# A change to a kernel

A Trainium2 kernel in raw Bass. Each change is traced through the code before it is run; then its result is given, and at the end why.

## The inputs

The reference program's inputs, by name, type and shape:

~~~text
x: float32 [4, 128, 64, 64]
L0_conv_g_w: float32 [64, 128]
L0_conv_g_b: float32 [64]
L0_conv_theta_w: float32 [64, 128]
L0_conv_theta_b: float32 [64]
L0_conv_phi_w: float32 [64, 128]
L0_conv_phi_b: float32 [64]
L0_conv_W_w: float32 [128, 64]
L0_conv_W_b: float32 [128]
L1_conv_Wq: float32 [128, 128]
L1_conv_bq: float32 [128]
L1_conv_Wk: float32 [128, 128]
L1_conv_bk: float32 [128]
L1_conv_Wv: float32 [128, 128]
L1_conv_bv: float32 [128]
~~~

## The kernel

This version passes the check below. Parts that the changes do not touch are left out, as marked.

~~~python
from contextlib import ExitStack
import concourse.bass as bass
from concourse import mybir
ALU = mybir.AluOpType
ACT = mybir.ActivationFunctionType
AX = mybir.AxisListType
F32 = mybir.dt.float32
F32R = mybir.dt.float32r
P = 128
QB = 512
KT = 128
TPG = 2
GC = TPG * QB
SUB = QB // P
P_BUFS = 8
LAG = 3
BATCH = 2
BATCH_AT = 1
PIECES_AT = [[3 if s in three else 2 if s < 14 else 0 for s in range(16)]
             for three in ((7, 8, 11, 13), (7, 8, 10, 12))]
TURN_PIECES_AT = [2] * 14 + [0, 0]
TAKE_AT = 3
FOLD_AT = 1
DEN_AT = 5
RDEN_AT = 8
OUT_AT = 10
FINISH_AT = (11, 9)
PHI_AT, G_AT = 9, 11
K_AT, V_AT = 11, 11
NEXT_Q_AT = 14
Q_LO_AT = 5
DIAG_AT = 14
ROW_AT = 15
K_LO_AT = 12
V_LO_AT = 14
HALVED = (1, 3, 5, 9, 11, 13)
class Step:
    def __init__(self, layer, b, i, i_known, prev, nxt, more, blocks, pieces_per_block):
        self.layer, self.b, self.i, self.prev, self.nxt = layer, b, i, prev, nxt
        self.parity = i_known % 2
        self.g = b * (2 * blocks) + layer * blocks + i
        self.nth = b * blocks + i
        self.turn = nxt == 1 and layer == 0
        self.ends = self.turn or nxt is None
        self.pieces = (self.g + 1) * pieces_per_block
        self.next_q = None
        if i_known < blocks - 2:
            self.next_q = (layer, b, i + 2)
        elif more and layer == 1:
            self.next_q = (0, b + 1, i_known + 2 - blocks)
        elif i_known == blocks - 2 and layer == 0:
            self.next_q = (1, b, 0)
        self.kv = layer == 0 and i_known > 0
        self.phi_g = layer == 1 and more
def build(nc, x, wT_theta, b_theta, wT_phi, b_phi, wT_g, b_g, wT_out, b_out,
          wT_q, b_q, w_k, b_k, wT_v, b_v, ident, out):
    B, C, N = x.shape
    IC = wT_theta.shape[1]
    assert C == P and 2 * IC == P and N % (2 * QB) == 0
    BLOCKS = N // QB
    TILES = N // KT
    GROUPS = TILES // TPG
    PIECES = SUB * BLOCKS
    assert all(GROUPS == len(a) and sum(a) == PIECES for a in PIECES_AT) and PIECES == sum(TURN_PIECES_AT) + SUB
    assert BLOCKS == 8 and LAG == 3
    ADDS = GROUPS - 1
    TPC = QB // KT
    SCALES = (1.0, float(C) ** -0.5)
    CONSTS = 20
    pieces = [(t, c) for c in range(BLOCKS) for t in range(SUB)]
    last_pieces = pieces[-SUB:]
    with ExitStack() as ctx:
        def sb(name, shape, dt=F32):
            return ctx.enter_context(nc.sbuf_tensor(name, shape, dt))
        def sem(name):
            return ctx.enter_context(nc.semaphore(name))
        mid = nc.dram_tensor("mid", [B, C, N], F32, kind="Internal").ap()
        scores = ctx.enter_context(nc.psum_tensor("scores", [P, 2, GC], F32))
        rough = ctx.enter_context(nc.psum_tensor("rough", [P, GC], F32))
        acc_out = ctx.enter_context(nc.psum_tensor("acc_out", [P, 2, QB], F32))
# ... lines 81 to 86 left out
        v_vals = sb("v_vals", [P, N])
        v_hi = sb("v_hi", [P, BLOCKS, TPG * KT], F32R)
        v_lo = sb("v_lo", [P, BLOCKS, TPG * KT], F32R)
        p_hi = sb("p_hi", [P, 2, GC], F32R)
        p_lo = sb("p_lo", [P, 2, GC], F32R)
        mid_new = sb("mid_new", [P, 2, QB])
        x_kv = sb("x_kv", [P, QB])
# ... lines 94 to 99 left out
        probs = sb("probs", [P, P_BUFS, GC])
        diag = sb("diag", [P, 2, QB], F32R)
        piece_max = sb("piece_max", [P, SUB, BLOCKS])
        sums = sb("sums", [P, 2, GC])
        shift_rows = sb("shift_rows", [P, 2, QB])
        total = sb("total", [P, QB])
# ... lines 106 to 121 left out
        TH_B, PHI_B, OUT_B, Q_B, K_B, V_B, K_S = (vec[:, i:i + 1] for i in range(7))
        g_bias = sb("g_bias", [P, 2])
        def first_image(c):
            return probs[:, 0:4].rearrange("p a (h c) -> p (a h) c", c=QB)[:, c]
        s_const = sem("s_const")
        s_set = sem("s_set")
# ... lines 128 to 140 left out
        s_p_lo = sem("s_p_lo")
        s_settled = {nc.gpsimd: sem("s_settled_pool"), nc.sync: sem("s_settled_sp")}
        s_rough = sem("s_rough")
        s_reduced = sem("s_reduced")
        s_qmax = sem("s_qmax")
        s_diag = sem("s_diag")
        s_row = sem("s_row")
        s_row_sb = sem("s_row_sb")
        s_shifted = sem("s_shifted")
        s_scores = sem("s_scores")
        s_whole = sem("s_whole")
        s_plus = sem("s_plus")
        s_used = sem("s_used")
        s_y = sem("s_y")
        s_fold = sem("s_fold")
        s_den = sem("s_den")
        s_rcol = sem("s_rcol")
        s_rparts = sem("s_rparts")
        s_rdiag = sem("s_rdiag")
        s_rden = sem("s_rden")
        s_wy = sem("s_wy")
        s_norm = sem("s_norm")
        s_done = sem("s_done")
        s_mid = sem("s_mid")
        s_stored = sem("s_stored")
        def cols(t, i, n=QB):
            return t[:, bass.ds(i * n, n)] if not isinstance(i, int) else t[:, i * n:(i + 1) * n]
        def image(t, b):
            return t[b] if isinstance(b, int) else t[bass.ds(b, 1)].rearrange("a c n -> (a c) n")
        def settle(eng):
            eng.sem_inc(s_settled[eng], 1)
        def rd(ap):
            return ap.bitcast(F32)
        def run_layer(eng, b, layer, prev, more, block):
            def step(i, i_known):
                nxt = layer if i_known < BLOCKS - 1 else (1 if layer == 0 else 0 if more else None)
                st = Step(layer, b, i, i_known, layer if i_known else prev, nxt, more,
                          BLOCKS, PIECES)
                block(st)
            step(0, 0)
            with eng.Fori(0, 2) as j:
                step(2 * j + 1, 1)
                step(2 * j + 2, 2)
            for i in range(5, BLOCKS):
                step(i, i)
        def run_all(eng, turn, block):
            run_layer(eng, 0, 0, None, True, block)
            with eng.Fori(0, B - 1) as b:
                turn(b)
                run_layer(eng, b, 1, None, True, block)
                run_layer(eng, b + 1, 0, 1, True, block)
            turn(B - 1)
            run_layer(eng, B - 1, 1, None, False, block)
        def added(g, s):
            return g * ADDS + max(s, 1) + P_BUFS
        def whole_of(g, s):
            return g * GROUPS + s + 3
        def probs_free(eng, g, s):
            eng.wait_ge(s_used, g * GROUPS + s + 1)
            eng.wait_ge(s_plus, added(g, s - P_BUFS) if s >= P_BUFS else g * ADDS + s + 1)
        def shifted(nth, s):
            return nth * GROUPS + s + 1
        def fold(eng, g, parity):
            eng.wait_ge(s_plus, added(g, GROUPS - 1))
            eng.wait_ge(s_den, g + 1)
            eng.tensor_tensor(total[:], sums[:, parity, 0:QB], sums[:, parity, QB:GC],
                              ALU.add).then_inc(s_fold, 1)
        def add(eng, layer, g, parity, s):
            if s == 0:
                return
            eng.wait_ge(s_whole, whole_of(g, s))
            if s == 1:
                eng.tensor_tensor(sums[:, parity], probs[:, 0], probs[:, 1], ALU.add).then_inc(s_plus, 1)
                return
            eng.wait_ge(s_plus, added(g, s - 1))
            eng.tensor_tensor(sums[:, parity], sums[:, parity], probs[:, s % P_BUFS],
                              ALU.add).then_inc(s_plus, 1)
        def halved(nth, s):
            return nth * len(HALVED) + HALVED.index(s) + 1
        def before(st):
            nth = st.nth - 1
            return st.prev, st.g - 1, nth, 1 - st.parity
        def end_of_layer0(b):
            return 0, b * (2 * BLOCKS) + BLOCKS - 1, b * BLOCKS + BLOCKS - 1, 1
        def two_banks(m):
            return cols(rough, m % 2)
        four_banks = (rough[:, 0:QB], rough[:, QB:GC], acc_out[:, 0], acc_out[:, 1])
        block = ctx.enter_context(nc.Block())
        @block.sync
        def _(sp):
            for h in range(2):
                sp.dma_start(probs[:, 2 * h:2 * h + 2].rearrange("p a c -> p (a c)"),
                             x[0][:, h * (N // 2):(h + 1) * (N // 2)]).then_inc(s_x0, 16)
            sp.wait_ge(s_set, 2)
# ... lines 235 to 244 left out
            def load_q(g, layer, b, i):
                sp.wait_ge(p_q, g)
                if layer == 1:
                    sp.wait_ge(s_mid, (b * BLOCKS + i) * 16 + 48)
                settle(sp)
                sp.dma_start(x_q[:], cols(image((x, mid)[layer], b), i)).then_inc(s_xq, 16)
            def load_residual(g, layer, b, i):
                sp.wait_ge(s_done, g + 2)
                settle(sp)
                sp.dma_start(x_res[:], cols(image((x, mid)[layer], b), i)).then_inc(s_xres, 16)
            def store_mid(b, i, parity):
                settle(sp)
                sp.dma_start(cols(image(mid, b), i), mid_new[:, parity]).then_inc(s_mid, 16)
            def store_out(b, i):
                settle(sp)
                sp.dma_start(cols(image(out, b), i), result[:]).then_inc(s_stored, 16)
# ... lines 261 to 277 left out
            def turn(b):
                _, g, _, parity = end_of_layer0(b)
                load_q(g + 2, 1, b, 1)
                sp.wait_ge(s_done, g + 3)
                store_mid(b, BLOCKS - 1, parity)
# ... lines 283 to 291 left out
        def _(pe):
            mm = nc.tensor.matmul
            def project(place, w, src, done):
                mm(place, w[:], src, start=True, stop=True).then_inc(done, 1)
            def project_keys(place, w, src, done):
                width = w.shape[1]
                for k in range(TPC):
                    last = mm(place[:, k * width:(k + 1) * width], src[:, k * KT:(k + 1) * KT], w[:],
                              start=True, stop=True)
                last.then_inc(done, 1)
            def next_queries(g, layer, place):
                pe.wait_ge(s_xq, 16 * g + 16)
                project(place, (wt_theta, wt_q)[layer], x_q[:], p_q)
            def rough_piece(layer, parity, piece, place):
                t, c = piece
                keys = (phi_a, k_hi)[layer]
                mm(place, qry_a[:, parity, t * P:(t + 1) * P], cols(keys, c), start=True, stop=True).then_inc(s_rough, 1)
            def shift_row(g, parity):
                pe.wait_ge(s_diag, g + 1)
                pe.wait_ge(s_done, g + 1)
                mm(acc_out[:, parity], ones_r[:], diag[:, parity], start=True, stop=True).then_inc(s_row, 1)
            def score_group(layer, prev, g, nth, last_nth, parity, s):
                if layer == 1 and s >= 2:
                    pe.wait_ge(s_shifted, shifted(nth, s - 2))
                elif s < 2 and prev == 1:
                    pe.wait_ge(s_shifted, shifted(last_nth, GROUPS + s - 2))
                else:
                    pe.wait_ge(s_whole, whole_of(g, s - 2))
                qa, qb = qry_a[:, parity], qry_b[:, parity]
                for h in range(TPG):
                    k = slice((s * TPG + h) * KT, (s * TPG + h + 1) * KT)
                    place = scores[:, s % 2, h * QB:(h + 1) * QB]
                    if layer == 0:
                        mm(place, phi_a[:, k], qa, start=True, stop=False)
                        if s == 0 and h == 0:
                            pe.wait_ge(s_row_sb, g + 1)
                        last = mm(place, phi_b[:, k], qb, start=False, stop=True)
                    else:
                        mm(place, k_hi[:, k], qa, start=True, stop=False)
                        mm(place, k_lo[:, k], qa, start=False, stop=False)
                        if s == 0 and h == 0:
                            pe.wait_ge(l_q, g + 1)
                        last = mm(place, k_hi[:, k], qb, start=False, stop=True)
                last.then_inc(s_scores, 1)
            def halved_values(b, g, nth, parity, s):
                pe.wait_ge(s_p_lo, halved(nth, s))
                pe.wait_ge(l_v, (b + 1) * BLOCKS)
                n = HALVED.index(s) % 2
                for h in range(TPG):
                    hi = v_hi[:, s // TPG, h * KT:(h + 1) * KT]
                    lo = v_lo[:, s // TPG, h * KT:(h + 1) * KT]
                    at = slice(h * QB, (h + 1) * QB)
                    mm(acc_out[:, parity], hi, p_hi[:, n, at], start=False, stop=False)
                    mm(acc_out[:, parity], hi, p_lo[:, n, at], start=False, stop=False)
                    last = mm(acc_out[:, parity], lo, p_hi[:, n, at], start=False, stop=False)
                last.then_inc(s_used, 1)
            def value_batch(g, parity, first):
                if first == 0:
                    pe.wait_ge(s_done, g + 1)
                    pe.wait_ge(s_row_sb, g + 1)
                for s in range(first, first + BATCH):
                    pe.wait_ge(s_whole, whole_of(g, s))
                    for h in range(TPG):
                        p = probs[:, s % P_BUFS, h * QB:(h + 1) * QB]
                        last = mm(acc_out[h * IC:(h + 1) * IC, parity], cols(g_vals, s * TPG + h, IC), p,
                                  start=s == 0, stop=s == GROUPS - 1)
                    last.then_inc(s_used, 1)
            def value_group(b, g, nth, parity, s):
                if s in HALVED:
                    halved_values(b, g, nth, parity, s)
                    return
                if s == 0:
                    pe.wait_ge(s_done, g + 1)
                    pe.wait_ge(s_row_sb, g + 1)
                pe.wait_ge(s_whole, whole_of(g, s))
                for h in range(TPG):
                    tile = s * TPG + h
                    p = probs[:, s % P_BUFS, h * QB:(h + 1) * QB]
                    last = mm(acc_out[:, parity], cols(v_vals, tile, KT), p,
                              start=tile == 0, stop=tile == TILES - 1)
                last.then_inc(s_used, 1)
            def values(st, s):
                if s < LAG and st.prev == 1:
                    value_group(st.b if st.layer == 1 else st.b - 1, st.g - 1, st.nth - 1, 1 - st.parity,
                                GROUPS + s - LAG)
                if s == BATCH_AT and st.prev == 0:
                    value_batch(st.g - 1, 1 - st.parity, GROUPS - BATCH)
                if s >= LAG and st.layer == 1:
                    value_group(st.b, st.g, st.nth, st.parity, s - LAG)
                if s > BATCH and s % BATCH == BATCH_AT and st.layer == 0:
                    value_batch(st.g, st.parity, s - BATCH - BATCH_AT)
            def denominators(g, parity):
                pe.wait_ge(s_y, g + 1)
                pe.wait_ge(s_fold, g + 1)
                for t in range(SUB):
                    last = mm(acc_out[:, parity, 2 * t:2 * t + 2], total[:, t * P:(t + 1) * P], ones[:, 0:2],
                              start=True, stop=True)
                last.then_inc(s_den, 1)
            def reciprocal_rows(g, parity):
                pe.wait_ge(s_rdiag, 2 * g + 2)
                mm(acc_out[:, parity], ones_r[:], rdiag[:, 0], start=True, stop=False)
                mm(acc_out[:, parity], ones_r[:], rdiag[:, 1], start=False, stop=True).then_inc(s_rden, 1)
            def out_projection(g, parity):
                pe.wait_ge(s_norm, g + 1)
                mm(acc_out[:, parity], wt_out[:], o_sb[:], start=True, stop=True).then_inc(s_wy, 1)
            pe.wait_ge(s_const, 16 * CONSTS)
            pe.wait_ge(s_set, 4)
            mm(rough[:, 0:2], wk[:], ones[:, 0:2], start=True, stop=True)
            mm(rough[:, QB:QB + 2], wt_out[:], g_bias[:], start=True, stop=True).then_inc(s_small, 1)
            pe.wait_ge(s_x0, 32)
            pe.wait_ge(s_vec, 2)
            next_queries(0, 0, rough[:, 0:QB])
            def first_pieces(c):
                if c == 0:
                    pe.wait_ge(h_q, 1)
                pe.wait_ge(l_phi, c + 2)
                for m in range(c * SUB, (c + 1) * SUB):
                    if m >= SUB:
                        pe.wait_ge(s_reduced, m - SUB + 2)
                    rough_piece(0, 0, pieces[m], four_banks[m % SUB])
# ... lines 412 to 425 left out
            def block_program(st):
# ... lines 427 to 493 left out
                if st.ends:
# ... lines 495 to 499 left out
                    if st.turn:
                        pe.wait_ge(s_whole, whole_of(st.g, GROUPS - 1))
                        next_queries(st.g + 2, 1, scores[:, 1, 0:QB])
                    denominators(st.g, st.parity)
# ... lines 504 to 506 left out
            def turn(b):
                _, g, nth, parity = end_of_layer0(b)
                pe.wait_ge(s_done, g + 3)
                pe.wait_ge(s_k_hi, nth + 1)
                pe.wait_ge(s_reduced, (g + 2) * PIECES - SUB + 1)
                for t, piece in enumerate(last_pieces):
                    rough_piece(1, 1 - parity, piece, four_banks[t])
                project_keys(scores[:, 1, QB:GC], wt_v, mid_new[:, parity], p_v)
            run_all(pe, turn, block_program)
        @block.scalar
        def _(act):
            def copy(dst, src, bias=None, scale=1.0):
                if bias is None:
                    return nc.scalar.activation(dst, src, ACT.Copy)
                return nc.scalar.activation(dst, src, ACT.Identity, bias=bias, scale=scale)
            def scaled(dst, src, scale):
                return nc.scalar.activation(dst, src[:], ACT.Copy, scale=scale)
            def take_q_whole(g, layer, src):
                act.wait_ge(p_q, g + 1)
                if not (isinstance(g, int) and g == 0):
                    act.wait_ge(l_q, g)
                copy(q_whole[:], src, (TH_B, Q_B)[layer])
            def take_q_hi(layer, parity, src):
                copy(qry_a[:, parity], src, (TH_B, Q_B)[layer]).then_inc(h_q, 1)
            def take_phi(n, c, src):
                act.wait_ge(p_phi, n + 1)
                act.wait_ge(l_phi, n + 1)
                copy(whole[0:IC], src[0:IC], PHI_B[0:IC])
                copy(cols(phi_b, c)[IC:P], src[IC:P], PHI_B[IC:P])
                copy(cols(phi_a, c), src, PHI_B).then_inc(h_phi, 1)
            def take_g(n, c, src):
                act.wait_ge(p_g, n + 1)
                copy(cols(g_vals, c, TPC * IC), src[:, 0:TPC * IC]).then_inc(h_g, 1)
            def make_k(n, c, src):
                act.wait_ge(l_k, n + 1)
                copy(cols(k_hi, c), src, K_B, K_S).then_inc(s_k_hi, 1)
                copy(whole[:], src, K_B, K_S).then_inc(h_k, 1)
            def take_v(n, c, src):
                act.wait_ge(p_v, n + 1)
                copy(v_hi[:, bass.ds(c, 1)] if not isinstance(c, int) else v_hi[:, c:c + 1],
                     src[:, TPG * KT:].unsqueeze(1))
                copy(cols(v_vals, c), src).then_inc(h_v, 1)
            def shift_to_row(layer, g, parity):
                act.wait_ge(s_row, g + 1)
                if layer == 0:
                    act.wait_ge(l_q, g + 1)
                    copy(qry_b[0:IC, parity], acc_out[0:IC, parity]).then_inc(s_row_sb, 1)
                else:
                    copy(shift_rows[:, parity], acc_out[:, parity]).then_inc(s_row_sb, 1)
            def reciprocal_diag(g, part):
                act.wait_ge(s_rparts, 2 * g + part + 1)
                for t in range(SUB):
                    last = scaled(rdiag[:, part, t * P:(t + 1) * P], idt, rd(rparts[:, part, t:t + 1]))
                last.then_inc(s_rdiag, 1)
            def take_output(g, parity):
                act.wait_ge(s_used, (g + 1) * GROUPS + P_BUFS)
                act.wait_ge(s_done, g + 2)
                copy(o_sb[:], acc_out[:, parity]).then_inc(s_y, 1)
            def probs_shifted(g, nth, s):
                act.wait_ge(s_shifted, shifted(nth, s))
                if s in HALVED:
                    n = HALVED.index(s)
                    act.wait_ge(s_used, g * GROUPS + HALVED[n - 2] + 1 + P_BUFS - (GROUPS if n < 2 else 0))
                    nc.scalar.activation(p_hi[:, n % 2], probs[:, s % P_BUFS], ACT.Exp, scale=SCALES[1])
                nc.scalar.activation(probs[:, s % P_BUFS], probs[:, s % P_BUFS], ACT.Exp,
                                     scale=SCALES[1]).then_inc(s_whole, 1)
            def probs_direct(g, s):
                act.wait_ge(s_scores, g * GROUPS + s + 1)
                probs_free(act, g, s)
                nc.scalar.activation(probs[:, s % P_BUFS], scores[:, s % 2], ACT.Exp,
                                     scale=SCALES[0]).then_inc(s_whole, 1)
            act.wait_ge(s_const, 16 * CONSTS)
            act.wait_ge(s_vec, 2)
            take_q_whole(0, 0, rough[:, 0:QB])
            take_q_hi(0, 0, rough[:, 0:QB])
            for c in range(BLOCKS):
                take_phi(c, c, scores[:, c % 2, 0:QB])
                take_g(c, c, scores[:, c % 2, QB:GC])
            shift_to_row(0, 0, 0)
            take_q_whole(1, 0, rough[:, 0:QB])
            take_q_hi(0, 1, rough[:, 0:QB])
            def block_program(st):
                free_bank = acc_out[:, 1 - st.parity]
                for s in range(GROUPS):
                    if s == GROUPS - 1 and st.next_q:
                        take_q_whole(st.g + 2, st.next_q[0], two_banks(1))
                    if s == ROW_AT and st.nxt is not None and not st.turn:
                        shift_to_row(st.nxt, st.g + 1, 1 - st.parity)
                    if s == TAKE_AT and st.prev is not None:
                        layer, g, _, parity = before(st)
                        take_output(g, parity)
                    if s == 0 and st.layer == 1 and st.prev is None:
                        shift_to_row(1, st.g, st.parity)
                    if st.layer == 0:
                        probs_direct(st.g, s)
                    if s == GROUPS - 1 and st.next_q:
                        act.wait_ge(s_scores, (st.g + 1) * GROUPS)
                        take_q_hi(st.next_q[0], st.parity, two_banks(1))
                    if st.layer == 1:
                        probs_shifted(st.g, st.nth, s)
                    if s in (DEN_AT + 1, DEN_AT + 2) and st.prev is not None:
                        reciprocal_diag(st.g - 1, s - DEN_AT - 1)
                    if st.phi_g:
                        n = (st.b + 1) * BLOCKS + st.i
                        if s == PHI_AT + 1:
                            act.wait_ge(l_k, (st.b + 1) * BLOCKS + 1)
                            take_phi(n, st.i, free_bank)
                        if s == G_AT + 1:
                            take_g(n, st.i, free_bank)
                    if st.kv:
                        n, c = st.nth - 1, st.i - 1
                        if s == K_AT:
                            act.wait_ge(s_done, st.g + 2)
                            act.wait_ge(l_phi, (st.b + 1) * BLOCKS + 1)
                            make_k(n, c, mid_new[:, 1 - st.parity])
                        if s == V_AT + 1:
# ... lines 623 to 631 left out
            def turn(b):
                _, g, nth, parity = end_of_layer0(b)
                act.wait_ge(s_done, g + 3)
                make_k(nth, BLOCKS - 1, mid_new[:, parity])
                take_v(nth, BLOCKS - 1, scores[:, 1, QB:GC])
            run_all(act, turn, block_program)
        @block.vector
        def _(dve):
            def reduce_piece(n, piece, src):
                t, c = piece
                dve.wait_ge(s_rough, n + 1)
                nc.vector.reduce_max(piece_max[:, t, c:c + 1], src, AX.X).then_inc(s_reduced, 1)
            def shift(g, parity):
                dve.wait_ge(s_reduced, (g + 1) * PIECES + 1)
                nc.vector.reduce_max(query_max, piece_max[:], AX.X).then_inc(s_qmax, 1)
                dve.wait_ge(s_qmax, g + 1)
                nc.vector.tensor_tensor(
                    diag[:, parity].rearrange("p (t c) -> p t c", c=P),
                    neg_ident[:].unsqueeze(1).to_broadcast([P, SUB, P]),
                    query_max.unsqueeze(2).to_broadcast([P, SUB, P]), ALU.mult).then_inc(s_diag, 1)
            def shift_scores(g, nth, parity, s):
                dve.wait_ge(s_scores, g * GROUPS + s + 1)
                probs_free(dve, g, s)
                dve.wait_ge(s_row_sb, g + 1)
                nc.vector.tensor_tensor(
                    probs[:, s % P_BUFS].rearrange("p (h c) -> p h c", c=QB),
                    scores[:, s % 2].rearrange("p (h c) -> p h c", c=QB),
                    shift_rows[:, parity].unsqueeze(1).to_broadcast([P, TPG, QB]), ALU.add).then_inc(s_shifted, 1)
            def reciprocals(g, parity):
                dve.wait_ge(s_den, g + 2)
                den = acc_out[:, parity, 0:2 * SUB].rearrange("p (t c) -> p t c", c=2)[:, :, 0:1]
                rcol = acc_out[:, parity, 2 * SUB:3 * SUB]
                nc.vector.reciprocal(rcol.unsqueeze(2), den).then_inc(s_rcol, 1)
                dve.wait_ge(s_rcol, g + 1)
                nc.vector.tensor_copy(rparts[:, 0], rcol).then_inc(s_rparts, 1)
                dve.wait_ge(s_rparts, 2 * g + 1)
                nc.vector.tensor_tensor(rparts[:, 1], rcol, rd(rparts[:, 0]), ALU.subtract).then_inc(s_rparts, 1)
            def normalise(layer, g, nth, parity):
                dve.wait_ge(s_rden, g + 1)
                if layer == 0:
                    nc.vector.tensor_tensor(o_sb[:], o_sb[:], acc_out[:, parity], ALU.mult).then_inc(s_norm, 1)
                else:
                    nc.vector.tensor_tensor(acc_out[:, parity], o_sb[:], acc_out[:, parity],
                                            ALU.mult).then_inc(s_norm, 1)
            def finish(layer, g, nth, parity):
                dve.wait_ge(s_xres, 16 * g + 16)
                if layer == 0:
                    dve.wait_ge(s_wy, nth + 1)
                    dve.wait_ge(s_mid, 16 * nth + 16)
                    src, dst, bias = acc_out[:, parity], mid_new[:, parity], OUT_B
                else:
                    dve.wait_ge(s_norm, g + 1)
                    dve.wait_ge(s_stored, 16 * nth + 16)
                    src, dst, bias = acc_out[:, parity], result[:], V_B
                nc.vector.scalar_tensor_tensor(out=dst, in0=src, scalar=bias, in1=x_res[:],
                                               op0=ALU.add, op1=ALU.add).then_inc(s_done, 1)
            for free, n in ((s_reduced, 1), (s_whole, 2), (s_plus, P_BUFS),
                            (s_den, 1), (s_used, P_BUFS), (s_done, 2), (s_stored, 16),
                            (s_mid, 32), (l_phi, 1), (l_k, 1)):
                dve.sem_inc(free, n)
            nc.vector.memset(ones[:], 1.0).then_inc(s_set, 1)
            nc.vector.memset(g_bias[:], 0.0).then_inc(s_set, 1)
            dve.wait_ge(s_set, 1)
            nc.vector.tensor_copy(ones_r[:], ones[:]).then_inc(s_set, 1)
            dve.wait_ge(s_const, 16 * CONSTS)
            nc.vector.tensor_scalar(neg_ident[:], idt[:], -1.0, None, ALU.mult).then_inc(s_set, 1)
            dve.wait_ge(s_set, 4)
            dve.wait_ge(s_small, 1)
            nc.vector.tensor_copy(K_S, rough[:, 0:1]).then_inc(s_vec, 1)
            nc.vector.tensor_tensor(OUT_B, rough[:, QB:QB + 1], vec[:, 7:8], ALU.add).then_inc(s_vec, 1)
            dve.wait_ge(s_vec, 2)
            for m, piece in enumerate(pieces):
                reduce_piece(m, piece, four_banks[m % SUB])
            shift(0, 0)
            def block_program(st):
                at = TURN_PIECES_AT if st.turn else PIECES_AT[st.layer]
                m = 0
                for s in range(GROUPS):
                    if st.prev is not None:
                        layer, g, nth, parity = before(st)
                        if s == DEN_AT + 1:
                            reciprocals(g, parity)
                        if s == RDEN_AT + 1:
                            normalise(layer, g, nth, parity)
                        if s == FINISH_AT[layer]:
                            finish(layer, g, nth, parity)
                    if s == DIAG_AT and st.nxt is not None and not st.turn:
                        shift(st.g + 1, 1 - st.parity)
                    if st.layer == 1:
                        shift_scores(st.g, st.nth, st.parity, s)
                    if st.nxt is not None:
                        for _ in range(min(at[s], 2)):
                            reduce_piece(st.pieces + m, pieces[m], two_banks(m))
                            m += 1
                    if st.nxt is not None and at[s] == 3:
                        reduce_piece(st.pieces + m, pieces[m], two_banks(m))
                        m += 1
                if st.ends:
                    add(dve, st.layer, st.g, st.parity, GROUPS - 2)
                    add(dve, st.layer, st.g, st.parity, GROUPS - 1)
                    fold(dve, st.g, st.parity)
                    reciprocals(st.g, st.parity)
                    normalise(st.layer, st.g, st.nth, st.parity)
                    finish(st.layer, st.g, st.nth, st.parity)
            def turn(b):
                _, g, _, parity = end_of_layer0(b)
                for t, piece in enumerate(last_pieces):
                    reduce_piece((g + 2) * PIECES - SUB + t, piece, four_banks[t])
                shift(g + 1, 1 - parity)
            run_all(dve, turn, block_program)
        @block.gpsimd
        def _(pool):
            def lo_part(dst, w, hi, done):
                nc.gpsimd.tensor_tensor(dst, w, rd(hi), ALU.subtract).then_inc(done, 1)
            def split_q(g, parity, first=False):
                pool.wait_ge(h_q, g + 1)
                if not first:
                    pool.wait_ge(s_whole, whole_of(g - 1, -1))
                lo_part(qry_b[:, parity], q_whole[:], qry_a[:, parity], l_q)
            def split_phi(n, c):
                pool.wait_ge(h_phi, n + 1)
                at = cols(phi_a, c)[0:IC]
                lo_part(at, whole[0:IC], at, l_phi)
            def split_k(n, c):
                pool.wait_ge(h_k, n + 1)
                lo_part(cols(k_lo, c), whole[:], cols(k_hi, c), l_k)
            def split_v(n, c):
                pool.wait_ge(h_v, n + 1)
                at = bass.ds(c, 1) if not isinstance(c, int) else slice(c, c + 1)
                lo_part(v_lo[:, at], cols(v_vals, 2 * c + 1, TPG * KT).unsqueeze(1), v_hi[:, at], l_v)
            def split_probs(g, nth, s):
                n = HALVED.index(s) % 2
                pool.wait_ge(s_whole, whole_of(g, s))
                lo_part(p_lo[:, n], probs[:, s % P_BUFS], p_hi[:, n], s_p_lo)
            nc.gpsimd.memset(phi_b[0:IC, :].bitcast(F32), 1.0 / IC).then_inc(s_ones, 1)
            split_q(0, 0, first=True)
            for c in range(BLOCKS):
                split_phi(c, c)
            def block_program(st):
                for s in range(GROUPS):
                    if st.layer == 1 and s in HALVED:
                        split_probs(st.g, st.nth, s)
                    if s < GROUPS - 2 or not st.ends:
                        add(pool, st.layer, st.g, st.parity, s)
                    if s == FOLD_AT and st.prev is not None:
                        fold(pool, st.g - 1, 1 - st.parity)
                    if s == Q_LO_AT and st.nxt is not None:
                        split_q(st.g + 1, 1 - st.parity)
                    if s == PHI_AT + 1 and st.phi_g:
                        split_phi((st.b + 1) * BLOCKS + st.i, st.i)
                    if s == K_LO_AT and st.kv:
                        split_k(st.nth - 1, st.i - 1)
                    if s == V_LO_AT and st.kv:
                        split_v(st.nth - 1, st.i - 1)
            def turn(b):
                _, _, nth, _ = end_of_layer0(b)
                split_k(nth, BLOCKS - 1)
                split_v(nth, BLOCKS - 1)
            run_all(pool, turn, block_program)
def kernel(x, L0_conv_g_w, L0_conv_g_b, L0_conv_theta_w, L0_conv_theta_b, L0_conv_phi_w, L0_conv_phi_b,
           L0_conv_W_w, L0_conv_W_b, L1_conv_Wq, L1_conv_bq, L1_conv_Wk, L1_conv_bk, L1_conv_Wv, L1_conv_bv):
# ... lines 793 to 795 left out
    def turned(w):
        return np.ascontiguousarray(np.asarray(w).T)
    def column(v):
        return np.asarray(v).reshape(-1, 1)
    shape = np.shape(x)
    arrays = {
# ... lines 802 to 812 left out
    args = {n: nc.dram_tensor(n, a.shape, mybir.dt.from_np(a.dtype), kind="ExternalInput").ap()
            for n, a in arrays.items()}
    out = nc.dram_tensor("out", arrays["x"].shape, F32, kind="ExternalOutput").ap()
# ... lines 816 to 819 left out
~~~

## The check

Each version is built for the chip and then run in the instruction-level simulator with its race detector on. The run must end, and the outputs must be finite and agree with the reference within bounds. A version can fail by a data race, a semaphore race, a deadlock, NaN or inf, wrong values, a read of memory that it has not written, or a refusal by the build. The simulator fills memory that was never written with NaN and refuses most reads of bytes that still belong to an earlier tile.

## Change 1, to the kernel above

~~~diff
--- before.py
+++ after.py
@@ -20,7 +20,7 @@
              for three in ((7, 8, 11, 13), (7, 8, 10, 12))]
 TURN_PIECES_AT = [2] * 14 + [0, 0]
 TAKE_AT = 3
-FOLD_AT = 1
+FOLD_AT = 0
 DEN_AT = 5
 RDEN_AT = 8
 OUT_AT = 10
@@ -33,7 +33,10 @@
 ROW_AT = 15
 K_LO_AT = 12
 V_LO_AT = 14
-HALVED = (1, 3, 5, 9, 11, 13)
+HALVED = (1, 3, 5, 7, 9, 11, 13, 15)
+SENT_AT = {3: 1, 5: 3, 7: 5, 9: 7, 11: 9, 13: 11, 15: 13}
+SENT_LAST_AT = 1
+JOIN_AT = 3
 class Step:
     def __init__(self, layer, b, i, i_known, prev, nxt, more, blocks, pieces_per_block):
         self.layer, self.b, self.i, self.prev, self.nxt = layer, b, i, prev, nxt
@@ -63,7 +66,9 @@
     PIECES = SUB * BLOCKS
     assert all(GROUPS == len(a) and sum(a) == PIECES for a in PIECES_AT) and PIECES == sum(TURN_PIECES_AT) + SUB
     assert BLOCKS == 8 and LAG == 3
-    ADDS = GROUPS - 1
+    ADDS = (GROUPS - 1, GROUPS // 2 - 1)
+    SENT = GROUPS // 2
+    assert GROUPS == 2 * P_BUFS == 2 * BLOCKS
     TPC = QB // KT
     SCALES = (1.0, float(C) ** -0.5)
     CONSTS = 20
@@ -153,6 +158,8 @@
         s_used = sem("s_used")
         s_y = sem("s_y")
         s_fold = sem("s_fold")
+        s_half = sem("s_half")
+        s_sent = sem("s_sent")
         s_den = sem("s_den")
         s_rcol = sem("s_rcol")
         s_rparts = sem("s_rparts")
@@ -191,29 +198,56 @@
                 run_layer(eng, b + 1, 0, 1, True, block)
             turn(B - 1)
             run_layer(eng, B - 1, 1, None, False, block)
-        def added(g, s):
-            return g * ADDS + max(s, 1) + P_BUFS
+        def added(st, s):
+            before_it = st.b * BLOCKS * sum(ADDS) + st.layer * BLOCKS * ADDS[0] + st.i * ADDS[st.layer]
+            return before_it + max(s // 2 if st.layer else s, 1) + P_BUFS
+        def added_before(st, s):
+            before_it = st.b * BLOCKS * sum(ADDS) + st.layer * BLOCKS * ADDS[0] + st.i * ADDS[st.layer]
+            last = st.prev if st.prev is not None else 0
+            return before_it + max(s // 2 if last else s, 1) + P_BUFS - ADDS[last]
+        def sent(st, s):
+            return 16 * (st.nth * SENT + s // 2 + 1)
+        def sent_before(st, s):
+            return 16 * (st.nth * SENT + s // 2 + 1 - SENT)
         def whole_of(g, s):
             return g * GROUPS + s + 3
-        def probs_free(eng, g, s):
-            eng.wait_ge(s_used, g * GROUPS + s + 1)
-            eng.wait_ge(s_plus, added(g, s - P_BUFS) if s >= P_BUFS else g * ADDS + s + 1)
+        def probs_free(eng, st, s):
+            eng.wait_ge(s_used, st.g * GROUPS + s + 1)
+            if s >= P_BUFS and st.layer == 1 and s % 2:
+                eng.wait_ge(s_sent, sent(st, s - P_BUFS))
+            elif s >= P_BUFS:
+                eng.wait_ge(s_plus, added(st, s - P_BUFS))
+            elif st.prev == 1 and s % 2:
+                eng.wait_ge(s_sent, sent_before(st, s + P_BUFS))
+            else:
+                eng.wait_ge(s_plus, added_before(st, s + P_BUFS))
         def shifted(nth, s):
             return nth * GROUPS + s + 1
-        def fold(eng, g, parity):
-            eng.wait_ge(s_plus, added(g, GROUPS - 1))
+        def fold(eng, layer, g, all_added):
+            eng.wait_ge(s_plus, all_added)
             eng.wait_ge(s_den, g + 1)
-            eng.tensor_tensor(total[:], sums[:, parity, 0:QB], sums[:, parity, QB:GC],
-                              ALU.add).then_inc(s_fold, 1)
-        def add(eng, layer, g, parity, s):
-            if s == 0:
+            eng.tensor_tensor(total[:], sums[:, 0, 0:QB], sums[:, 0, QB:GC],
+                              ALU.add).then_inc(s_half if layer else s_fold, 1)
+        def join_sent(eng, nth, all_sent):
+            eng.wait_ge(s_sent, all_sent)
+            eng.wait_ge(s_half, 2 * nth + 1)
+            eng.tensor_tensor(total[:], total[:], sums[:, 1, 0:QB], ALU.add).then_inc(s_half, 1)
+            eng.wait_ge(s_half, 2 * nth + 2)
+            eng.tensor_tensor(total[:], total[:], sums[:, 1, QB:GC], ALU.add).then_inc(s_fold, 1)
+        def add(eng, st, s):
+            first = 2 if st.layer else 1
+            if s < first or (st.layer and s % 2):
                 return
-            eng.wait_ge(s_whole, whole_of(g, s))
-            if s == 1:
-                eng.tensor_tensor(sums[:, parity], probs[:, 0], probs[:, 1], ALU.add).then_inc(s_plus, 1)
+            eng.wait_ge(s_whole, whole_of(st.g, s))
+            if s == first:
+                if st.prev == 1:
+                    eng.wait_ge(s_half, 2 * st.nth - 1)
+                elif not (isinstance(st.g, int) and st.g == 0):
+                    eng.wait_ge(s_fold, st.g)
+                eng.tensor_tensor(sums[:, 0], probs[:, 0], probs[:, first], ALU.add).then_inc(s_plus, 1)
                 return
-            eng.wait_ge(s_plus, added(g, s - 1))
-            eng.tensor_tensor(sums[:, parity], sums[:, parity], probs[:, s % P_BUFS],
+            eng.wait_ge(s_plus, added(st, s - first))
+            eng.tensor_tensor(sums[:, 0], sums[:, 0], probs[:, s % P_BUFS],
                               ALU.add).then_inc(s_plus, 1)
         def halved(nth, s):
             return nth * len(HALVED) + HALVED.index(s) + 1
@@ -343,7 +377,8 @@
                     at = slice(h * QB, (h + 1) * QB)
                     mm(acc_out[:, parity], hi, p_hi[:, n, at], start=False, stop=False)
                     mm(acc_out[:, parity], hi, p_lo[:, n, at], start=False, stop=False)
-                    last = mm(acc_out[:, parity], lo, p_hi[:, n, at], start=False, stop=False)
+                    last = mm(acc_out[:, parity], lo, p_hi[:, n, at], start=False,
+                              stop=s * TPG + h == TILES - 1)
                 last.then_inc(s_used, 1)
             def value_batch(g, parity, first):
                 if first == 0:
@@ -570,9 +605,9 @@
                     nc.scalar.activation(p_hi[:, n % 2], probs[:, s % P_BUFS], ACT.Exp, scale=SCALES[1])
                 nc.scalar.activation(probs[:, s % P_BUFS], probs[:, s % P_BUFS], ACT.Exp,
                                      scale=SCALES[1]).then_inc(s_whole, 1)
-            def probs_direct(g, s):
-                act.wait_ge(s_scores, g * GROUPS + s + 1)
-                probs_free(act, g, s)
+            def probs_direct(st, s):
+                act.wait_ge(s_scores, st.g * GROUPS + s + 1)
+                probs_free(act, st, s)
                 nc.scalar.activation(probs[:, s % P_BUFS], scores[:, s % 2], ACT.Exp,
                                      scale=SCALES[0]).then_inc(s_whole, 1)
             act.wait_ge(s_const, 16 * CONSTS)
@@ -598,7 +633,7 @@
                     if s == 0 and st.layer == 1 and st.prev is None:
                         shift_to_row(1, st.g, st.parity)
                     if st.layer == 0:
-                        probs_direct(st.g, s)
+                        probs_direct(st, s)
                     if s == GROUPS - 1 and st.next_q:
                         act.wait_ge(s_scores, (st.g + 1) * GROUPS)
                         take_q_hi(st.next_q[0], st.parity, two_banks(1))
@@ -649,14 +684,18 @@
                     diag[:, parity].rearrange("p (t c) -> p t c", c=P),
                     neg_ident[:].unsqueeze(1).to_broadcast([P, SUB, P]),
                     query_max.unsqueeze(2).to_broadcast([P, SUB, P]), ALU.mult).then_inc(s_diag, 1)
-            def shift_scores(g, nth, parity, s):
-                dve.wait_ge(s_scores, g * GROUPS + s + 1)
-                probs_free(dve, g, s)
-                dve.wait_ge(s_row_sb, g + 1)
+            def shift_scores(st, s):
+                dve.wait_ge(s_scores, st.g * GROUPS + s + 1)
+                probs_free(dve, st, s)
+                dve.wait_ge(s_row_sb, st.g + 1)
                 nc.vector.tensor_tensor(
                     probs[:, s % P_BUFS].rearrange("p (h c) -> p h c", c=QB),
                     scores[:, s % 2].rearrange("p (h c) -> p h c", c=QB),
-                    shift_rows[:, parity].unsqueeze(1).to_broadcast([P, TPG, QB]), ALU.add).then_inc(s_shifted, 1)
+                    shift_rows[:, st.parity].unsqueeze(1).to_broadcast([P, TPG, QB]), ALU.add).then_inc(s_shifted, 1)
+            def add_last(st, s):
+                dve.wait_ge(s_whole, whole_of(st.g, s))
+                dve.wait_ge(s_plus, added(st, s))
+                nc.vector.tensor_tensor(sums[:, 0], sums[:, 0], probs[:, s % P_BUFS], ALU.add).then_inc(s_plus, 1)
             def reciprocals(g, parity):
                 dve.wait_ge(s_den, g + 2)
                 den = acc_out[:, parity, 0:2 * SUB].rearrange("p (t c) -> p t c", c=2)[:, :, 0:1]
@@ -718,7 +757,7 @@
                     if s == DIAG_AT and st.nxt is not None and not st.turn:
                         shift(st.g + 1, 1 - st.parity)
                     if st.layer == 1:
-                        shift_scores(st.g, st.nth, st.parity, s)
+                        shift_scores(st, s)
                     if st.nxt is not None:
                         for _ in range(min(at[s], 2)):
                             reduce_piece(st.pieces + m, pieces[m], two_banks(m))
@@ -727,9 +766,14 @@
                         reduce_piece(st.pieces + m, pieces[m], two_banks(m))
                         m += 1
                 if st.ends:
-                    add(dve, st.layer, st.g, st.parity, GROUPS - 2)
-                    add(dve, st.layer, st.g, st.parity, GROUPS - 1)
-                    fold(dve, st.g, st.parity)
+                    add(dve, st, GROUPS - 2)
+                    if st.layer == 0:
+                        add(dve, st, GROUPS - 1)
+                        fold(dve, 0, st.g, added(st, GROUPS - 1))
+                    else:
+                        add_last(st, GROUPS - 1)
+                        fold(dve, 1, st.g, added(st, GROUPS - 1) + 1)
+                        join_sent(dve, st.nth, sent(st, GROUPS - 3))
                     reciprocals(st.g, st.parity)
                     normalise(st.layer, st.g, st.nth, st.parity)
                     finish(st.layer, st.g, st.nth, st.parity)
@@ -763,6 +807,16 @@
                 n = HALVED.index(s) % 2
                 pool.wait_ge(s_whole, whole_of(g, s))
                 lo_part(p_lo[:, n], probs[:, s % P_BUFS], p_hi[:, n], s_p_lo)
+            def send_first(st):
+                pool.wait_ge(s_whole, whole_of(st.g, 1))
+                pool.wait_ge(s_fold, st.g)
+                settle(pool)
+                nc.gpsimd.dma_start(sums[:, 1], probs[:, 1]).then_inc(s_sent, 16)
+            def send(written, sent_so_far, s):
+                pool.wait_ge(s_whole, written)
+                pool.wait_ge(s_sent, sent_so_far)
+                settle(pool)
+                nc.gpsimd.dma_start(sums[:, 1], probs[:, s % P_BUFS], accum_op=ALU.add).then_inc(s_sent, 16)
             nc.gpsimd.memset(phi_b[0:IC, :].bitcast(F32), 1.0 / IC).then_inc(s_ones, 1)
             split_q(0, 0, first=True)
             for c in range(BLOCKS):
@@ -772,9 +826,21 @@
                     if st.layer == 1 and s in HALVED:
                         split_probs(st.g, st.nth, s)
                     if s < GROUPS - 2 or not st.ends:
-                        add(pool, st.layer, st.g, st.parity, s)
-                    if s == FOLD_AT and st.prev is not None:
-                        fold(pool, st.g - 1, 1 - st.parity)
+                        add(pool, st, s)
+                    if st.prev is not None:
+                        layer, g, nth, _ = before(st)
+                        if s == FOLD_AT:
+                            fold(pool, layer, g, added_before(st, GROUPS - 1))
+                        if s == SENT_LAST_AT and layer == 1:
+                            send(whole_of(g, GROUPS - 1), sent_before(st, GROUPS - 3), GROUPS - 1)
+                        if s == JOIN_AT and layer == 1:
+                            join_sent(pool, nth, sent_before(st, GROUPS - 1))
+                    if st.layer == 1 and s in SENT_AT:
+                        n = SENT_AT[s]
+                        if n == 1:
+                            send_first(st)
+                        else:
+                            send(whole_of(st.g, n), sent(st, n - 2), n)
                     if s == Q_LO_AT and st.nxt is not None:
                         split_q(st.g + 1, 1 - st.parity)
                     if s == PHI_AT + 1 and st.phi_g:
~~~

### Trace

1. Hunks in order.
 - Constants: FOLD_AT becomes 0; HALVED grows to eight entries with 7 and 15; SENT_AT, SENT_LAST_AT and JOIN_AT are new.
 - ADDS becomes (15, 7), and SENT is 8.
 - New semaphores s_half and s_sent.
 - `added`, `added_before`, `sent`, `sent_before`, `probs_free`, `fold`, `join_sent` and `add` now use sums[:, 0] for engine adds and sums[:, 1] for DMA accumulation.
 - PE: the stop flag moves to halved group 15.
 - ACT: `probs_direct` takes st.
 - DVE: `shift_scores` takes st; `add_last` and a new end sequence appear.
 - Pool: `send_first`, `send` and a reordered block body.

2. Add counts. Layer 0 adds at s=1..15, which is 15. Layer 1 adds at s=2,4..14, which is 7. The base `b*8*22 + layer*120 + i*ADDS[layer]` gives 0 for g=0, 120 for b=0 layer 1 i=0, 127 for i=1, and 176 for b=1 layer 0. With the seed of 8, `added(st, s)` in layer 1 is base+8+s//2. For s=4 the add waits for `added(st, 2)` = base+9, the first add. In layer 0, s=2 waits for base+9. These agree.

3. `added_before`. At g=0, s=0 it is 0+8+8-15 = 1, and s=7 gives 8, met by the seed. Layer 1 i=0 has prev None, so last=0: 120+15+8-15 = 128 for s=7, which is all 120 layer-0 adds. Layer 0 of b=1, prev 1, s=0: 176+4+8-7 = 181. The previous base is 169, plus 8 plus 4 is 181, the add of group 8. Correct.

4. Does an odd slot get reused too soon? In layer 1, s=9 waits for `sent(st, 1)` = 16*(8*nth+1), the completion of the first DMA. s=15 waits for send 7, 16*(8*nth+4). In the next block s=7 waits for `sent_before(st, 15)` = 16*(8*nth+8-8), so all eight of the previous block. Layer 0 after layer 1 has nth=(b+1)*8, one above the previous nth of b*8+7, so the same formula holds. In layer 1 the split on Pool also reads the slot; s_used covers it, since `halved_values` waits for s_p_lo before it increments s_used.

5. Even slots. The first layer-1 add reads probs 0 and 2. Group 8 waits for `added(st, 0)` = base+9 through max(0,1), and group 10 for `added(st, 2)` = base+9. Both name that add.

6. Can two accumulating DMAs overlap, or share increments of s_sent? send 3 waits for `sent(st, 1)`, and send 13 waits for send 11. Send 15 at s=1 of the next block waits for `sent_before(st, 13)` = 16*(8*nth-1), seven completions of the previous block. The Trainium skill's DMA page says only the full increment means the data landed, and that an accumulate needs the earlier one's semaphore; each wait in `send` is for the full multiple with nothing later in flight. `send_first` has no s_sent wait, but `wait_ge(s_fold, st.g)` follows `join_sent`, which waits for all sent. In layer 1 i=0 the previous fold is DVE's at the turn, itself behind every earlier join through the s_den chain.

7. Is the DMA legal? It is fp32 to fp32, [P, 1024], SBUF to SBUF, issued from gpsimd. The DMA page gives accumulation to SWDGE only, and this is that queue. Its source probs[:, n] is ready by `wait_ge(s_whole, ...)`, set by the Exp that rewrites the slot in place. The destination is first written by a plain copy, so no unwritten bytes are accumulated.

8. sums[:, 0] now has no parity. Could block g+1 overwrite it before fold g reads it? Pool does fold at s=0, with all_added base+8, every add of the previous block. The first add comes at s=1 or 2. With prev 1 it waits for `s_half >= 2*nth-1`; the fold of nth-1 brings s_half to 2*(nth-1)+1, equal. With prev 0 or after the turn it waits for `s_fold >= st.g`. At g=0 nothing is waited for, and nothing was folded. Closed.

9. total. Fold waits for `s_den >= g+1`, with g the block being folded, so denominators of g-1 have read it (seed 1). Join waits for 2*nth+1, then 2*nth+2, then increments s_fold. Per layer-1 block s_half rises by 2 and s_fold by 1. PE waits for `s_fold >= g+1`, after the third write.

10. The end block, layer 1. Pool adds up to s=12 and sends 1..13. DVE `add(14)` waits for `added(st, 12)` = base+14. `add_last` waits for `added(st, 15)` = base+15, the seventh add, and makes base+16. Fold waits for that. Join waits for `sent(st, 13)`, seven sends. Group 15 is counted once. The turn block uses the layer 0 branch: adds 14 and 15, then fold; s_fold keeps one per block. Increments of s_plus from Pool and DVE are chained by the waits, and those of s_half through s_den.

11. p_hi and p_lo with eight halved groups. Slot n%2: groups 13 and 15 are indices 6 and 7, slots 0 and 1. For n=0 ACT waits for s_used at g*16+13+1+8-16, previous group 13; for n=1, previous group 15. Both match their slots. Pool writes p_lo after s_whole of that group, which follows the same ACT wait.

12. v_hi for groups 7 and 15 uses indices 3 and 7; `take_v` writes every c, 7 at the turn, and `split_v` matches. The second half of chunk c is tiles 4c+2 and 4c+3, group 2c+1, so s//2 is right. The old `stop=tile == TILES - 1` lay in group 15, now halved; the new expression is true at 15*2+1=31.

13. Deadlock. ACT s=1 needs PE's previous group 13, done in `values` at s=0; ACT s=3 needs group 15, at s=2. Group 15 needs Pool's split at s=15 of the previous block, which needs only ACT's exp 15. That exp needs used group 11, done at PE s=14, whose score needs shifted 12. Pool s=3 waits for whole 3, then send 15's completion, then joins; PE denominators come at s=5 and DVE reciprocals at s=6. DVE s=7 needs send 15, issued at Pool s=1. DVE s=11 needs send 3, issued at Pool s=5. Every wait points backward. PE's block order is partly left out (lines 427 to 493); the printed helpers show no new wait there except the s_p_lo and l_v ones of `halved_values`.

14. `settle(pool)` uses s_settled[nc.gpsimd], which is declared; nothing printed waits for it. No buffer is added. The largest s_sent value is near 1024*B.

15. Weighing. No printed line leaves a reuse unordered, a count wrong or a cycle. The riskiest new access is the accumulating DMA into sums[:, 1] beside the next block's `send_first`, closed by `join_sent`'s wait on s_sent and by `pool.wait_ge(s_fold, st.g)`. Remaining risk lies in unprinted PE lines and in how the build takes the accumulating DMA. The forecast is a pass.

Verdict before the run: it passes the check (chance of passing: 81 in 100).

### Result

The version passed the check. It also gave the right result on a Trainium2 chip.

## Why change 1 passed

A near version deadlocked:

~~~text
DeadlockException: Deadlock detected!
simulate(): machine quiescent with 25 timeline(s) still parked — deadlock:
  Core 0: DVE waits for PE, PE waits for PL, PL waits for DVE.
  The program has branches, so an instruction said to be still to come may never run.
  Core 0: DVE is stuck at I-13768 (Reciprocal, kernel.py:701): s_den (Sem141) is 9 and must be >= 10. PE I-2999 (Matmult, kernel.py:420) would add 1, but comes 3 instructions after I-2996, where PE is stuck; 17 more instructions would add to it.
  C
~~~

From that version to this one:

~~~diff
--- before.py
+++ after.py
@@ -241,5 +241,7 @@
             eng.wait_ge(s_whole, whole_of(st.g, s))
             if s == first:
-                if not (isinstance(st.g, int) and st.g == 0):
+                if st.prev == 1:
+                    eng.wait_ge(s_half, 2 * st.nth - 1)
+                elif not (isinstance(st.g, int) and st.g == 0):
                     eng.wait_ge(s_fold, st.g)
                 eng.tensor_tensor(sums[:, 0], probs[:, 0], probs[:, first], ALU.add).then_inc(s_plus, 1)
~~~

The place that could most easily break is the first add of a block that follows a layer 1 block. `sums[:, 0]` has no parity now, so that add must wait until the previous sum is folded. `join_sent` alone raises `s_fold` for a layer 1 block, and Pool runs it at `JOIN_AT = 3`, while its first add comes at s = 1 or 2. A wait on `s_fold >= st.g` there would stand ahead of its own increment in Pool's queue.

This version waits for `s_half, 2 * st.nth - 1`. The fold at `FOLD_AT = 0` brings `s_half` to 2*(nth-1)+1, the same number, and `join_sent` never reads `sums[:, 0]`.

The near version kept `s_fold`. Its `s_den` is 9: seed 1 plus blocks 0 to 7. DVE needs 10, the denominators of block 8. PE is likely held in `denominators(8)` by `s_fold >= 9`: I-2999 ends its four matmuls and I-2996 begins them. Pool is likely held at s = 2 of block 9 by the same value. The message lists Pool as waiting for DVE, likely because DVE's end-of-layer code also increments `s_fold`; Pool's own `join_sent` lies behind the stuck wait.

The rule comes from the code: a queue cannot pass a wait whose needed increment it issues later.

The trace in hindsight. The forecast was right. Step 8 decided it: it quoted the `s_half` wait and matched 2*nth-1 with the fold's count. It closed only the overwrite, though; step 13 said "Every wait points backward" without setting the first add at s = 1 or 2 against the join at s = 3, the place where the near version stopped. Step 13's placing of the denominators at s = 5 and its PE order rest on left-out lines. The result settles the doubts about whether the build takes the accumulating DMA and whether the hidden PE lines cause a deadlock; the chip run gave the right result as well.

To carry over. When a buffer loses its double copy and its release is split into two semaphores, check that each reuse waits for the increment of the last reader of that part, and that on the same queue this increment comes before the wait.
